# Finer-grained spilling and stacking of the split Q and K parts on the sync queue, with the front and tail steps of all engines moved by a slot

A Trainium2 kernel in raw Bass, reviewed for correctness before it was run.

## The reference

~~~python
import numpy as np
import jax
import jax.numpy as jnp
def _softmax(x, axis=-1):
    return jax.nn.softmax(x, axis=axis)
def _gelu(x):
    return jax.nn.gelu(x, approximate=True)
def _silu(x):
    return jax.nn.silu(x)
def _sigmoid(x):
    return jax.nn.sigmoid(x)
def _layernorm(x, axis=-1, eps=1e-05):
    m = jnp.mean(x, axis=axis, keepdims=True)
    v = jnp.var(x, axis=axis, keepdims=True)
    return (x - m) / jnp.sqrt(v + eps)
def _scatter_add(tgt, idx, src, axis=0):
    return tgt.at[idx].add(src)
def _segment_sum(src, seg, n):
    return jax.ops.segment_sum(src, seg, n)
kernel_name = 'mk_macaron_d1_jaxref_r8_c0410f'
def setup_inputs(seed: int=0):
    np.random.seed(seed)
    _w = jnp.asarray
    def _L0_attn_setup():
        import jax, jax.numpy as jnp
        import numpy as np
        DIM = 128
        N_HEADS = 16
        HEAD_DIM = DIM // N_HEADS
        HIDDEN = 352
        WINDOW_PER_SIDE = 128
        EPS = 1e-05
        THETA = 10000.0
        def rope_cos_sin(seqlen, head_dim):
            freqs = 1.0 / THETA ** (jnp.arange(0, head_dim, 2, dtype=jnp.float32) / head_dim)
            t = jnp.arange(seqlen, dtype=jnp.float32)
            ang = jnp.outer(t, freqs)
            return (jnp.cos(ang), jnp.sin(ang))
        def apply_rope(x, cos, sin):
            xr = x[..., 0::2]
            xi = x[..., 1::2]
            c = cos[None, :, None, :]
            s = sin[None, :, None, :]
            or_ = xr * c - xi * s
            oi_ = xr * s + xi * c
            return jnp.stack([or_, oi_], axis=-1).reshape(x.shape)
        def layernorm(x, g, b):
            mu = jnp.mean(x, axis=-1, keepdims=True)
            var = jnp.mean(jnp.square(x - mu), axis=-1, keepdims=True)
            return (x - mu) * jax.lax.rsqrt(var + EPS) * g + b
        def attention(x, wq, wk, wv, wo):
            b, s, _ = x.shape
            scale = HEAD_DIM ** (-0.5)
            q = (x @ wq).reshape(b, s, N_HEADS, HEAD_DIM)
            k = (x @ wk).reshape(b, s, N_HEADS, HEAD_DIM)
            v = (x @ wv).reshape(b, s, N_HEADS, HEAD_DIM)
            cos, sin = rope_cos_sin(s, HEAD_DIM)
            q = apply_rope(q, cos, sin)
            k = apply_rope(k, cos, sin)
            i = jnp.arange(s)[:, None]
            j = jnp.arange(s)[None, :]
            mask = (j <= i) & (i - j <= WINDOW_PER_SIDE)
            scores = jnp.einsum('bqhd,bkhd->bhqk', q, k) * scale
            scores = jnp.where(mask[None, None], scores, jnp.finfo(scores.dtype).min)
            probs = jax.nn.softmax(scores, axis=-1)
            out = jnp.einsum('bhqk,bkhd->bqhd', probs, v).reshape(b, s, -1)
            return out @ wo
        def ffn(x, w1, w2, w3):
            return jax.nn.silu(x @ w1) * (x @ w3) @ w2
        key = jax.random.key(seed)
        ks = jax.random.split(key, 9)
        sd = 0.02
        x = jax.random.normal(ks[0], (4, 256, DIM), dtype=jnp.float32)
        wq = jax.random.normal(ks[1], (DIM, DIM), dtype=jnp.float32) * sd
        wk = jax.random.normal(ks[2], (DIM, DIM), dtype=jnp.float32) * sd
        wv = jax.random.normal(ks[3], (DIM, DIM), dtype=jnp.float32) * sd
        wo = jax.random.normal(ks[4], (DIM, DIM), dtype=jnp.float32) * sd
        w1 = jax.random.normal(ks[5], (DIM, HIDDEN), dtype=jnp.float32) * sd
        w2 = jax.random.normal(ks[6], (HIDDEN, DIM), dtype=jnp.float32) * sd
        w3 = jax.random.normal(ks[7], (DIM, HIDDEN), dtype=jnp.float32) * sd
        ln1_g = jnp.ones((DIM,), jnp.float32)
        ln1_b = jnp.zeros((DIM,), jnp.float32)
        ln2_g = jnp.ones((DIM,), jnp.float32)
        ln2_b = jnp.zeros((DIM,), jnp.float32)
        return dict(x=x, wq=wq, wk=wk, wv=wv, wo=wo, w1=w1, w2=w2, w3=w3, ln1_g=ln1_g, ln1_b=ln1_b, ln2_g=ln2_g, ln2_b=ln2_b)
    _L0_attn_in = _L0_attn_setup()
    def _L0_ffn_setup():
        import jax, jax.numpy as jnp
        import numpy as np
        INPUT_SIZE = 128
        OUTPUT_SIZE = 128
        key = jax.random.key(seed)
        kx, kt, kp, ktn, kpn = jax.random.split(key, 5)
        x = jax.random.normal(kx, (8, 256, INPUT_SIZE), dtype=jnp.float32)
        theta = jax.random.normal(kt, (INPUT_SIZE, OUTPUT_SIZE), dtype=jnp.float32) * 0.02
        phi = jax.random.normal(kp, (INPUT_SIZE, OUTPUT_SIZE), dtype=jnp.float32) * 0.02
        theta_noise = jax.random.normal(ktn, (INPUT_SIZE, OUTPUT_SIZE), dtype=jnp.float32) * 0.01
        phi_noise = jax.random.normal(kpn, (INPUT_SIZE, OUTPUT_SIZE), dtype=jnp.float32) * 0.01
        return {'x': x, 'theta': theta, 'phi': phi, 'theta_noise': theta_noise, 'phi_noise': phi_noise}
    _L0_ffn_in = _L0_ffn_setup()
    _d = {'L0_attn_x': _L0_attn_in['x'], 'L0_attn_wq': _L0_attn_in['wq'], 'L0_attn_wk': _L0_attn_in['wk'], 'L0_attn_wv': _L0_attn_in['wv'], 'L0_attn_wo': _L0_attn_in['wo'], 'L0_attn_w1': _L0_attn_in['w1'], 'L0_attn_w2': _L0_attn_in['w2'], 'L0_attn_w3': _L0_attn_in['w3'], 'L0_attn_ln1_g': _L0_attn_in['ln1_g'], 'L0_attn_ln1_b': _L0_attn_in['ln1_b'], 'L0_attn_ln2_g': _L0_attn_in['ln2_g'], 'L0_attn_ln2_b': _L0_attn_in['ln2_b'], 'L0_ffn_theta': _L0_ffn_in['theta'], 'L0_ffn_phi': _L0_ffn_in['phi'], 'L0_ffn_theta_noise': _L0_ffn_in['theta_noise'], 'L0_ffn_phi_noise': _L0_ffn_in['phi_noise']}
    _x0 = _d['L0_attn_x']
    _d['L0_attn_x'] = jax.random.normal(jax.random.fold_in(jax.random.key(seed), 1), (8, 512, 128), dtype=_x0.dtype)
    del _x0
    return _d
def reference(L0_attn_x, L0_attn_wq, L0_attn_wk, L0_attn_wv, L0_attn_wo, L0_attn_w1, L0_attn_w2, L0_attn_w3, L0_attn_ln1_g, L0_attn_ln1_b, L0_attn_ln2_g, L0_attn_ln2_b, L0_ffn_theta, L0_ffn_phi, L0_ffn_theta_noise, L0_ffn_phi_noise):
    def _L0_attn_ref(x, wq, wk, wv, wo, w1, w2, w3, ln1_g, ln1_b, ln2_g, ln2_b):
        import jax, jax.numpy as jnp
        import numpy as np
        DIM = 128
        N_HEADS = 16
        HEAD_DIM = DIM // N_HEADS
        HIDDEN = 352
        WINDOW_PER_SIDE = 128
        EPS = 1e-05
        THETA = 10000.0
        def rope_cos_sin(seqlen, head_dim):
            freqs = 1.0 / THETA ** (jnp.arange(0, head_dim, 2, dtype=jnp.float32) / head_dim)
            t = jnp.arange(seqlen, dtype=jnp.float32)
            ang = jnp.outer(t, freqs)
            return (jnp.cos(ang), jnp.sin(ang))
        def apply_rope(x, cos, sin):
            xr = x[..., 0::2]
            xi = x[..., 1::2]
            c = cos[None, :, None, :]
            s = sin[None, :, None, :]
            or_ = xr * c - xi * s
            oi_ = xr * s + xi * c
            return jnp.stack([or_, oi_], axis=-1).reshape(x.shape)
        def layernorm(x, g, b):
            mu = jnp.mean(x, axis=-1, keepdims=True)
            var = jnp.mean(jnp.square(x - mu), axis=-1, keepdims=True)
            return (x - mu) * jax.lax.rsqrt(var + EPS) * g + b
        def attention(x, wq, wk, wv, wo):
            b, s, _ = x.shape
            scale = HEAD_DIM ** (-0.5)
            q = (x @ wq).reshape(b, s, N_HEADS, HEAD_DIM)
            k = (x @ wk).reshape(b, s, N_HEADS, HEAD_DIM)
            v = (x @ wv).reshape(b, s, N_HEADS, HEAD_DIM)
            cos, sin = rope_cos_sin(s, HEAD_DIM)
            q = apply_rope(q, cos, sin)
            k = apply_rope(k, cos, sin)
            i = jnp.arange(s)[:, None]
            j = jnp.arange(s)[None, :]
            mask = (j <= i) & (i - j <= WINDOW_PER_SIDE)
            scores = jnp.einsum('bqhd,bkhd->bhqk', q, k) * scale
            scores = jnp.where(mask[None, None], scores, jnp.finfo(scores.dtype).min)
            probs = jax.nn.softmax(scores, axis=-1)
            out = jnp.einsum('bhqk,bkhd->bqhd', probs, v).reshape(b, s, -1)
            return out @ wo
        def ffn(x, w1, w2, w3):
            return jax.nn.silu(x @ w1) * (x @ w3) @ w2
        h = x + attention(layernorm(x, ln1_g, ln1_b), wq, wk, wv, wo)
        out = h + ffn(layernorm(h, ln2_g, ln2_b), w1, w2, w3)
        return out
    def _L0_ffn_ref(x, theta, phi, theta_noise, phi_noise):
        import jax, jax.numpy as jnp
        import numpy as np
        INPUT_SIZE = 128
        OUTPUT_SIZE = 128
        real = jnp.einsum('bti,io->bto', x, jnp.cos(theta + theta_noise))
        imag = jnp.einsum('bti,io->bto', x, jnp.sin(phi + phi_noise))
        return jnp.sqrt(real * real + imag * imag)
    x = L0_attn_x
    x = x + 0.5 * _L0_ffn_ref(_layernorm(x, axis=-1), L0_ffn_theta, L0_ffn_phi, L0_ffn_theta_noise, L0_ffn_phi_noise)
    x = x + _L0_attn_ref(_layernorm(x, axis=-1), L0_attn_wq, L0_attn_wk, L0_attn_wv, L0_attn_wo, L0_attn_w1, L0_attn_w2, L0_attn_w3, L0_attn_ln1_g, L0_attn_ln1_b, L0_attn_ln2_g, L0_attn_ln2_b)
    x = x + 0.5 * _L0_ffn_ref(_layernorm(x, axis=-1), L0_ffn_theta, L0_ffn_phi, L0_ffn_theta_noise, L0_ffn_phi_noise)
    return x
_drawn_inputs = setup_inputs
def setup_inputs(seed=0):
    import zlib
    import numpy as np
    out = dict(_drawn_inputs(seed))
    spreads = {'L0_attn_ln1_g': (1.0, 0.6),
     'L0_attn_ln1_b': (0.0, 0.8),
     'L0_attn_ln2_g': (1.0, 0.6),
     'L0_attn_ln2_b': (0.0, 0.8)}
    factors = {'L0_attn_wq': 8.0,
     'L0_attn_wk': 8.0,
     'L0_attn_wv': 8.0,
     'L0_attn_wo': 8.0,
     'L0_attn_w1': 8.0,
     'L0_attn_w2': 8.0,
     'L0_attn_w3': 8.0,
     'L0_ffn_theta': 8.0,
     'L0_ffn_theta_noise': 8.0}
    for name, (base, spread) in spreads.items():
        noise = np.random.default_rng([zlib.crc32(name.encode()), seed]).standard_normal(out[name].shape)
        drawn = base * np.exp(spread * noise) if base else spread * noise
        out[name] = jnp.asarray(drawn.astype(out[name].dtype))
    for name, factor in factors.items():
        out[name] = (out[name] * factor).astype(out[name].dtype)
    return out
~~~

## The kernel before

This version passed the check below.

Parts that the change does not touch are left out, as marked.

~~~python
import math
import concourse.bass as bass
import concourse.mybir as mybir
import numpy as np
from contextlib import ExitStack
FP32 = mybir.dt.float32
BF16 = mybir.dt.bfloat16
ALU = mybir.AluOpType
ACT = mybir.ActivationFunctionType
AX = mybir.AxisListType.X
BATCH, SEQ, DIM = 8, 512, 128
HEADS = 16
HD = DIM // HEADS
HIDDEN = 352
P = 128
TILES = SEQ // P
PAIRS = HEADS // 2
QUADS = HEADS // 4
CHUNKS = [(0, 128), (128, 128), (256, 96)]
EPS = 1e-5
TINY = 1e-19
THETA = 10000.0
SCALE = HD ** -0.5
NEG = -1e30
SLOTS_Q = (0, 0, 0, 1, 1, 2)
SLOTS_K = (0, 1, 2, 0, 1, 0)
SPLIT_ROWS = 16 * len(SLOTS_Q)
SHIFT_ROWS = SPLIT_ROWS + 1
K_DMAS, Q_DMAS = 16 * 3, 16 * 12
A_USES = 7
MAX_AT = ((0, 1), (2,), (3,), (4,), (5,), (6,), (), ())
UNITS = 2 * 4 * QUADS
def build(nc, x, cos_t, sin_t, wq, wk, wv, wo, w1, w2, w3, g1, b1, g2, b2,
          theta, phi, theta_n, phi_n, out):
    ctx = ExitStack()
    with ctx:
        def sb(name, shape, dt=FP32):
            return ctx.enter_context(nc.sbuf_tensor(name, shape, dt))
        def sem(name):
            return ctx.enter_context(nc.semaphore(name))
# ... lines 41 to 77 left out
        vaug = sb("vaug", [P, 2, TILES, HEADS, 32])
        qz = sb("qz", [P, 2, PAIRS, 2, SEQ], BF16)
        ks = sb("ks", [P, 2, PAIRS, SEQ], BF16)
        mx = sb("mx", [P, 2, 2, 2, TILES])
# ... lines 82 to 106 left out
        s_ps = ctx.enter_context(nc.psum_tensor("s_ps", [P, 3, 512], FP32))
        a_ps = ctx.enter_context(nc.psum_tensor("a_ps", [P, 2, 512], FP32))
        o_ps = ctx.enter_context(nc.psum_tensor("o_ps", [P, 512], FP32))
        f_ps = ctx.enter_context(nc.psum_tensor("f_ps", [P, 512], FP32))
        t_ps = ctx.enter_context(nc.psum_tensor("t_ps", [P, 512], FP32))
# ... lines 112 to 145 left out
        roped_ready = sem("roped_ready")
        high_ready = sem("high_ready")
        resid_q = sem("resid_q")
        resid_k = sem("resid_k")
        mid_ready = sem("mid_ready")
        low_q = sem("low_q")
        low_k = sem("low_k")
        q_spilled = sem("q_spilled")
        k_spilled = sem("k_spilled")
        k_stacked = sem("k_stacked")
        q_stacked = sem("q_stacked")
        max_scores = sem("max_scores")
        max_done = sem("max_done")
# ... lines 159 to 163 left out
        masked = sem("masked")
        pv_done = sem("pv_done")
        o_out = sem("o_out")
        oT_mm = sem("oT_mm")
# ... lines 168 to 195 left out
        q_dram = nc.dram_tensor("q_dram", (3, P, SEQ), BF16).ap()
        k_dram = nc.dram_tensor("k_dram", (PAIRS, 3, 16, SEQ), BF16).ap()
        block = ctx.enter_context(nc.Block())
        N_WEIGHTS = 18
        last = BATCH - 1
        def wait_alone(eng, s, n):
            eng.wait_ge(s, n)
            eng.sem_inc(waits_passed, 1)
        def batches(eng, front, body, tail):
            front(0, 0)
            body(0, 0, True, False)
            with eng.Fori(0, (BATCH - 2) // 2) as pair:
                body(2 * pair + 1, 1, True, True)
                body(2 * pair + 2, 0, True, True)
            body(last, last % 2, False, True)
            tail(last, last % 2)
        @block.sync
        def _(sp):
            for dst, src in (
                (raw[:, 0, :], theta), (raw[:, 1, :], theta_n), (raw[:, 2, :], phi), (raw[:, 3, :], phi_n),
                (wqk[:, 0, :], wq), (wqk[:, 2, :], wk), (wv_sb[:, :], wv), (cos_sb[:, :], cos_t),
                (sin_sb[:, :], sin_t), (wo_sb[:, :], wo), (w1_sb[:, :], w1), (w3_sb[:, :], w3),
                (w2_sb[:, 0:2, :], w2[0:256, :].rearrange("(c p) d -> p c d", p=P)),
                (w2_sb[0:96, 2, :], w2[256:352, :]),
                (gb[:, 0:1], g1), (gb[:, 1:2], b1), (gb[:, 2:3], g2), (gb[:, 3:4], b2),
            ):
                sp.dma_start(dst, src).then_inc(weights_in, 16)
            sp.sem_inc(stored, 16)
            def load_x(f, p):
                if not (isinstance(f, int) and f < 2):
                    wait_alone(sp, x1_ready, f - 1)
                sp.dma_start(xt[:, p, :, :], x[f].rearrange("(t p) d -> p t d", p=P)).then_inc(x_in, 16)
            def stack(f, p):
                if not (isinstance(f, int) and f < 1):
                    wait_alone(sp, q_stacked, Q_DMAS * f)
                    wait_alone(sp, k_stacked, K_DMAS * f)
                for part, (s, n) in enumerate(((high_ready, 2 * f + 1), (mid_ready, 2 * f + 1), (low_q, f + 1))):
                    sp.wait_ge(s, n)
                    sp.dma_start(q_dram[part], parts[:, 0, part, :]).then_inc(q_spilled, 16)
                wait_alone(sp, q_spilled, 48 * (f + 1))
                if not (isinstance(f, int) and f < 2):
                    sp.wait_ge(pv_done, 16 * (f - 1))
                for j, part in enumerate(SLOTS_Q):
                    for g in range(2):
                        src = q_dram[part].rearrange("(s g d) n -> g d s n", g=2, d=HD)
                        sp.dma_start(qz[16 * j + 8 * g:16 * j + 8 * g + 8, p, :, g, :], src[g]).then_inc(q_stacked, 16)
                for part, (s, n) in enumerate(((high_ready, 2 * f + 2), (mid_ready, 2 * f + 2), (low_k, f + 1))):
                    sp.wait_ge(s, n)
                    sp.dma_start(k_dram[:, part], parts[:, 1, part, :]).then_inc(k_spilled, 16)
                sp.wait_ge(k_spilled, 48 * (f + 1))
                for row, n in ((0, 3), (48, 2), (80, 1)):
                    sp.dma_start(ks[row:row + 16 * n, p, :, :],
                                 k_dram[:, 0:n].rearrange("s a r n -> (a r) s n")).then_inc(k_stacked, 16)
            def store(w):
                wait_alone(sp, x3_ready, w + 1)
                sp.dma_start(out[w].rearrange("(t p) d -> p t d", p=P), x3[:, :, :]).then_inc(stored, 16)
            def step(f, p):
                stack(f, p)
                if not (isinstance(f, int) and f == last):
                    load_x(f + 1, 1 - p)
                if not (isinstance(f, int) and f < 2):
                    store(f - 2)
            load_x(0, 0)
            step(0, 0)
            step(1, 1)
            with sp.Fori(1, BATCH // 2 - 1) as pair:
                step(2 * pair, 0)
                step(2 * pair + 1, 1)
            step(BATCH - 2, 0)
            step(last, 1)
            store(BATCH - 2)
            store(last)
            sp.wait_ge(stored, 16 * BATCH + 16)
        @block.gpsimd
        def _(pool):
            for n, (t, v) in enumerate(((ident, 0.0), (ident_b, 0.0), (band_mask, 0.0), (causal_mask, 0.0))):
                nc.gpsimd.memset(t[:], v).then_inc(consts_made, 1)
            pool.wait_ge(consts_made, 4)
            nc.gpsimd.memset(ks[96:128, :, :, :], 1.0).then_inc(masks_made, 1)
            pool.wait_ge(masks_made, 1)
            for t in (ident, ident_b):
                nc.gpsimd.affine_select(out=t[:, :], in_=t[:, :], compare_op=ALU.not_equal, fill=1.0, base=0,
                                        pattern=[[-1, P]], channel_multiplier=1).then_inc(masks_made, 1)
            nc.gpsimd.affine_select(out=causal_mask[:], in_=causal_mask[:], compare_op=ALU.is_ge, fill=NEG, base=0,
                                    pattern=[[0, 4], [-1, P]], channel_multiplier=1).then_inc(masks_made, 1)
            nc.gpsimd.affine_select(out=band_mask[:], in_=band_mask[:], compare_op=ALU.is_ge, fill=NEG, base=0,
                                    pattern=[[0, 2], [1, 2 * P]], channel_multiplier=-1).then_inc(consts_made, 1)
            pool.wait_ge(consts_made, 5)
            nc.gpsimd.affine_select(out=band_mask[:], in_=band_mask[:], compare_op=ALU.is_ge, fill=NEG, base=P,
                                    pattern=[[0, 2], [-1, 2 * P]], channel_multiplier=1).then_inc(masks_made, 1)
            def norm(dst, src, negm, rs, done):
                for t in range(TILES):
                    ins = nc.gpsimd.tensor_scalar(dst[:, t, :], src[:, t, :], negm[:, t:t + 1], rs[:, t:t + 1],
                                                  ALU.add, ALU.mult)
                ins.then_inc(done, 1)
# ... lines 291 to 301 left out
            def f_resid_q(f):
                pool.wait_ge(high_ready, 2 * f + 1)
                nc.gpsimd.tensor_tensor(resid[:, 0, :], roped[:, 0, :], parts[:, 0, 0, :], ALU.subtract).then_inc(resid_q, 1)
            def f_low_q(f):
                pool.wait_ge(mid_ready, 2 * f + 1)
                pool.wait_ge(resid_q, f + 1)
                nc.gpsimd.tensor_tensor(parts[:, 0, 2, :], resid[:, 0, :], parts[:, 0, 1, :], ALU.subtract).then_inc(low_q, 1)
            def mask(b, s):
                kt = s % 4
# ... lines 311 to 328 left out
                pool.wait_ge(x2_rstd, w + 1)
                wait_alone(pool, x2_negm, w + 1)
                norm(n3, x2, t_negm[:, 1], t_rs[:, 1], n3_ready)
            def first(f, p):
                f_n0(f, p)
                f_yn(f, p)
                f_rope(f, 0)
                f_resid_q(f)
                f_low_q(f)
                f_rope(f, 1)
            def body(b, p, has_front, has_tail):
                f, w = b + 1, b - 1
                for h in range(UNITS):
                    if h % 2 == 1:
                        mask(b, h // 2)
                    if has_front:
                        if h == 1:
                            f_n0(f, 1 - p)
                        if h == 11:
                            f_yn(f, 1 - p)
                        if h == 15:
                            f_rope(f, 0)
                        if h == 17:
                            f_resid_q(f)
                            f_rope(f, 1)
                        if h == 19:
                            f_low_q(f)
                    if has_tail:
                        if h == 9:
                            t_n2(w)
                        if h in (14, 16, 18):
                            t_u(w, (h - 14) // 2)
                        if h == 24:
                            t_n3(w)
            def tail(w, p):
                t_n2(w)
                for c in range(3):
                    t_u(w, c)
                t_n3(w)
            batches(pool, first, body, tail)
        @block.scalar
        def _(act):
            act.sem_inc(tail_act, 3)
            act.wait_ge(angles, 6)
            nc.scalar.activation(spec_w[:, 0:P], ang[:, 0, :], ACT.Sin).then_inc(spec_ready, 1)
            nc.scalar.activation(spec_w[:, P:2 * P], ang[:, 1, :], ACT.Sin).then_inc(spec_ready, 1)
            act.preload_act_table_set("natural_log_exp_and_others")
            def rsqrt(dst, tmp, var, lnsem, done, n):
                nc.scalar.activation(tmp, var, ACT.Ln, bias=eps_ap[:, 0:1]).then_inc(lnsem, 1)
                act.wait_ge(lnsem, n)
                nc.scalar.activation(dst, tmp, ACT.Exp, scale=-0.5).then_inc(done, 1)
            def magnitude(dst, tmp, z, lnsem, done, n):
                nc.scalar.activation(tmp, z, ACT.Ln, bias=eps_ap[:, 1:2]).then_inc(lnsem, 1)
                act.wait_ge(lnsem, n)
                nc.scalar.activation(dst, tmp, ACT.Exp, scale=0.5, bias=eps_ap[:, 2:3]).then_inc(done, 1)
            def f_rs0(f):
                act.wait_ge(x_mv, f + 1)
                rsqrt(f_rs[:, 0, :], f_ln[:, 0, :], f_mv[:, 0, :, 1], x_lnvar, x_rstd, f + 1)
            def f_n0T(f):
                act.wait_ge(front_mm, 9 * f + 1)
                nc.scalar.activation(n0T[:, :], f_ps[:, :], ACT.Copy).then_inc(front_act, 1)
            def f_square(f, half):
                act.wait_ge(front_mm, 9 * f + 2 + half)
                nc.scalar.activation(f_sq[:, 2 * half:2 * half + 2, :].rearrange("p t n -> p (t n)"), f_ps[:, :],
                                     ACT.Square).then_inc(front_act, 1)
# ... lines 394 to 402 left out
            def f_high(f, i):
                act.wait_ge(roped_ready, 2 * f + i + 1)
                if not (isinstance(f, int) and f < 1):
                    act.wait_ge(k_spilled if i else q_spilled, 48 * f)
                nc.scalar.activation(parts[:, i, 0, :], roped[:, i, :], ACT.Copy).then_inc(high_ready, 1)
            def f_mid(f, i):
                act.wait_ge(resid_k if i else resid_q, f + 1)
                nc.scalar.activation(parts[:, i, 1, :], resid[:, i, :], ACT.Copy).then_inc(mid_ready, 1)
            def maxT(a, c):
                act.wait_ge(maxT_mm, 4 * a + c + 1)
                if not (isinstance(a, int) and 4 * a + c < 2):
                    act.wait_ge(shift_in, 16 * (4 * a + c - 1))
                nc.scalar.activation(mxT[:, c % 2, :], a_ps[0:16, 1, 0:P], ACT.Copy, scale=-1.0).then_inc(maxT_out, 1)
            def shift(a, p, c):
                act.wait_ge(maxT_out, 4 * a + c + 1)
                dst = qz[SPLIT_ROWS:SHIFT_ROWS, p, 2 * c:2 * c + 2, :, :].rearrange("o s g n -> o (s g n)")
                act.dma_start(dst, mxT[:, c % 2, :]).then_inc(shift_in, 16)
            def exp(b, v):
                kt = (v % 8) // 2
                act.wait_ge(scores, 32 * b + v + 1)
                if not (isinstance(b, int) and 16 * b + v // 2 < 4):
                    act.wait_ge(pv_done, 16 * b + v // 2 - 3)
                n = 2 * P if kt < 3 else P
                bank = s_ps[:, v % 3, 0:2 * n].rearrange("p (g n) -> p g n", g=2)
                nc.scalar.activation(prob[:, (v // 2) % 4, v % 2, :, 0:n], bank, ACT.Exp, scale=SCALE).then_inc(exp_done, 1)
            def o_copy(b, c):
                act.wait_ge(pv_done, 16 * b + 4 * c + 4)
                nc.scalar.activation(o_sb[:, :], o_ps[:, :], ACT.Copy).then_inc(o_out, 1)
            def t_rs0(w):
# ... lines 432 to 444 left out
            def t_n3T(w):
                act.wait_ge(tail_mm, 13 * w + 11)
                nc.scalar.activation(n3T[:, :], t_ps[:, :], ACT.Copy).then_inc(tail_act, 1)
            def t_square(w, half):
                act.wait_ge(tail_mm, 13 * w + 12 + half)
                nc.scalar.activation(t_sq[:, 2 * half:2 * half + 2, :].rearrange("p t n -> p (t n)"), t_ps[:, :],
# ... lines 451 to 454 left out
            def first(f, p):
                f_rs0(f)
                f_n0T(f)
                f_square(f, 0)
                f_square(f, 1)
                f_mag1(f)
                f_rs1(f)
                f_rs2(f)
                f_high(f, 0)
                f_mid(f, 0)
                f_high(f, 1)
                f_mid(f, 1)
                maxT(f, 0)
                shift(f, p, 0)
            def body(b, p, has_front, has_tail):
                f, w = b + 1, b - 1
                for h in range(UNITS):
                    exp(b, h)
                    if h == 2 and has_tail:
                        o_copy(w, 3)
                    if h in (10, 18, 26):
                        o_copy(b, h // 8 - 1)
                    if h in (6, 14, 22):
                        maxT(b, h // 8 + 1)
                        shift(b, p, h // 8 + 1)
                    if h == 30 and has_front:
                        maxT(f, 0)
                        shift(f, 1 - p, 0)
                    if has_tail:
                        if h == 8:
                            t_rs0(w)
                        if h in (13, 15, 17):
                            t_sig(w, (h - 13) // 2)
                        if h == 23:
                            t_rs1(w)
                        if h == 25:
                            t_n3T(w)
                        if h in (26, 27):
                            t_square(w, h - 26)
                        if h == 29:
                            t_mag2(w)
                    if has_front:
                        if h == 0:
                            f_rs0(f)
                        if h == 2:
                            f_n0T(f)
                        if h in (3, 4):
                            f_square(f, h - 3)
                        if h == 6:
                            f_mag1(f)
                        if h == 9:
                            f_rs1(f)
                        if h == 10:
                            f_rs2(f)
                        if h == 16:
                            f_high(f, 0)
                        if h == 18:
                            f_high(f, 1)
                            f_mid(f, 0)
                        if h == 20:
                            f_mid(f, 1)
            def tail(w, p):
                o_copy(w, 3)
                t_rs0(w)
                for c in range(3):
                    t_sig(w, c)
                t_rs1(w)
                t_n3T(w)
                t_square(w, 0)
                t_square(w, 1)
                t_mag2(w)
            batches(act, first, body, tail)
        @block.vector
        def _(dve):
            nc.vector.memset(qz[:], 0.0).then_inc(consts_dve, 1)
            nc.vector.memset(vaug[:], 1.0).then_inc(consts_dve, 1)
            for i, v in enumerate((EPS, TINY, math.log(0.5), 1.0)):
                nc.vector.memset(eps_ap[:, i:i + 1], v).then_inc(consts_dve, 1)
            dve.wait_ge(weights_in, 16 * N_WEIGHTS)
            nc.vector.tensor_tensor(ang[:, 0, :], raw[:, 0, :], raw[:, 1, :], ALU.add).then_inc(angles, 1)
            nc.vector.tensor_tensor(ang[:, 1, :], raw[:, 2, :], raw[:, 3, :], ALU.add).then_inc(angles, 1)
# ... lines 536 to 551 left out
            for i in (0, 2):
                src = wqk[:, i, :].rearrange("p (j e) -> p j e", e=2)
                dst = wqk[:, i + 1, :].rearrange("p (j e) -> p j e", e=2)
                nc.vector.tensor_scalar(dst[:, :, 0], src[:, :, 1], -1.0, None, ALU.mult).then_inc(rot_ready, 1)
                nc.vector.tensor_copy(dst[:, :, 1], src[:, :, 0]).then_inc(rot_ready, 1)
            def stats(src, st, mv, negm, s_st, s_mv, s_neg, n):
                for t in range(TILES):
                    ins = nc.vector.bn_stats(st[:, t, :], src[:, t, :])
                ins.then_inc(s_st, 1)
                wait_alone(dve, s_st, n)
# ... lines 562 to 593 left out
            def f_rot(f, i, j):
                dve.wait_ge(front_mm, 9 * f + 5 + 2 * i + j)
                nc.vector.tensor_tensor(rot[:, i, j, :], f_ps[:, :], (sin_sb if j else cos_sb)[:, :], ALU.mult).then_inc(front_dve, 1)
            def f_v(f, p):
                dve.wait_ge(front_mm, 9 * f + 9)
                if not (isinstance(f, int) and f < 2):
                    dve.wait_ge(pv_done, 16 * (f - 1))
                nc.vector.tensor_copy(vaug[:, p, :, :, 0:HD].rearrange("p t h d -> p (t h) d"),
                                      f_ps[:, :].rearrange("p (a d) -> p a d", d=HD)).then_inc(front_dve, 1)
            def f_resid_k(f):
                dve.wait_ge(high_ready, 2 * f + 2)
                nc.vector.tensor_tensor(resid[:, 1, :], roped[:, 1, :], parts[:, 1, 0, :], ALU.subtract).then_inc(resid_k, 1)
            def f_low_k(f):
                dve.wait_ge(mid_ready, 2 * f + 2)
                nc.vector.tensor_tensor(parts[:, 1, 2, :], resid[:, 1, :], parts[:, 1, 1, :], ALU.subtract).then_inc(low_k, 1)
            def amax(a, c, j):
                dve.wait_ge(max_scores, A_USES * (4 * a + c) + j + 1)
                bank = a_ps[:, j % 2, :]
                if j == 0:
                    dst = mx[:, c % 2, :, :, 0]
                    src = bank.rearrange("p (s g n) -> p s g n", s=2, g=2)
                else:
                    t, pr = (j + 1) // 2, (j + 1) % 2
                    dst, src = mx[:, c % 2, pr, :, t], bank.rearrange("p (g n) -> p g n", g=2)
                nc.vector.tensor_reduce(dst, src, AX, ALU.max).then_inc(max_done, 1)
            def o_norm(b, c):
                dve.wait_ge(oT_mm, 4 * b + c + 1)
                oT = o_ps[:, :].rearrange("p (t h n) -> p t h n", t=TILES, h=4)
                nc.vector.reciprocal(rden[:, :, :], oT[:, :, :, HD]).then_inc(den_done, 1)
                dve.wait_ge(den_done, 4 * b + c + 1)
                if c == 0 and not (isinstance(b, int) and b < 1):
                    dve.wait_ge(tail_mm, 13 * (b - 1) + 1)
                for t in range(TILES):
                    dst = attn[:, t, 32 * c:32 * c + 32].rearrange("p (h d) -> p h d", h=4)
                    ins = nc.vector.tensor_tensor(dst, oT[:, t, :, 0:HD],
                                                  rden[:, t, :].unsqueeze(2).to_broadcast([P, 4, HD]), ALU.mult)
                ins.then_inc(attn_done, 1)
            def t_attnT(w):
# ... lines 632 to 665 left out
                nc.vector.tensor_tensor(x3[:, :, :], x2[:, :, :], t_z[:, :, :], ALU.add).then_inc(x3_ready, 1)
            def first(f, p):
                f_stats0(f, p)
                f_x1(f, p)
                f_x1b(f, p)
                f_vy(f)
                f_y(f, p)
                f_rs2(f)
                f_n1T(f)
                f_rot(f, 0, 0)
                f_rot(f, 0, 1)
                f_rot(f, 1, 0)
                f_rot(f, 1, 1)
                f_v(f, p)
                f_resid_k(f)
                f_low_k(f)
                for j in range(A_USES):
                    amax(f, 0, j)
            def body(b, p, has_front, has_tail):
                f, w = b + 1, b - 1
                for h in range(UNITS):
                    c, k = divmod(h, 8)
                    if h == 0 and has_front:
                        f_stats0(f, 1 - p)
                    if c < 3 or has_front:
                        for j in MAX_AT[k]:
                            amax(*((b, c + 1) if c < 3 else (f, 0)), j)
                    if h == 3 and has_tail:
                        o_norm(w, 3)
                    if h in (11, 19, 27):
                        o_norm(b, h // 8 - 1)
                    if has_tail:
                        if h == 5:
                            t_attnT(w)
                        if h == 7:
                            t_h(w, 1 - p)
                        if h == 11:
                            t_n2T(w)
                        if h in (12, 13, 14):
                            t_up(w, h - 12)
                        if h in (15, 17, 19):
                            t_gate(w, (h - 15) // 2)
                        if h == 22:
                            t_x2(w)
                        if h == 28:
                            t_z2(w)
                        if h == 30:
                            t_x3(w)
                    if has_front:
                        if h == 5:
                            f_x1(f, 1 - p)
                        if h == 8:
                            f_x1b(f, 1 - p)
                        if h == 9:
                            f_vy(f)
                            f_y(f, 1 - p)
                        if h == 10:
                            f_rs2(f)
                        if h == 12:
                            f_n1T(f)
                        if h in (13, 14, 15, 16):
                            f_rot(f, (h - 13) // 2, (h - 13) % 2)
                        if h == 17:
                            f_v(f, 1 - p)
                        if h == 19:
                            f_resid_k(f)
                        if h == 21:
                            f_low_k(f)
            def tail(w, p):
                o_norm(w, 3)
                t_attnT(w)
                t_h(w, p)
                t_n2T(w)
                for c in range(3):
                    t_up(w, c)
                for c in range(3):
                    t_gate(w, c)
                t_x2(w)
                t_z2(w)
                t_x3(w)
            batches(dve, first, body, tail)
        @block.tensor
        def _(pe):
# ... lines 749 to 753 left out
            pe.wait_ge(spec_ready, 2)
            def transposes(dst, src, done):
                for t in range(TILES):
                    ins = nc.tensor.transpose(dst[:, t * P:(t + 1) * P], src[:, t, :], ident[:, :])
                ins.then_inc(done, 1)
            def spectral(dst, srcT, half, done):
# ... lines 760 to 764 left out
            def f_T0(f):
                pe.wait_ge(n0_ready, f + 1)
                if not (isinstance(f, int) and f < 1):
                    pe.wait_ge(front_dve, 6 * f)
                transposes(f_ps, n0, front_mm)
            def f_spec(f, half):
                pe.wait_ge(front_act, 3 * f + 1 + half)
                spectral(f_ps, n0T, half, front_mm)
# ... lines 773 to 784 left out
            def amax(a, p, c, j):
                quad = 4 * a + c
                if c == 0 and j == 0:
                    pe.wait_ge(k_stacked, K_DMAS * (a + 1))
                    pe.wait_ge(q_stacked, Q_DMAS * (a + 1))
                first_ever = isinstance(a, int) and a == 0 and c == 0
                if j >= 2 or (j == 0 and not first_ever):
                    pe.wait_ge(max_done, A_USES * quad + max(j - 1, 0))
                if j == 1 and not first_ever:
                    pe.wait_ge(maxT_out, quad)
                bank = a_ps[:, j % 2, :]
                if j == 0:
                    mm(bank, ident_b[:, :], causal_mask[:].rearrange("p h n -> p (h n)"), start=True, stop=True)
                    for hh in range(4):
                        pr, g = 2 * c + hh // 2, hh % 2
                        ins = mm(bank[:, hh * P:(hh + 1) * P], qz[0:SPLIT_ROWS, p, pr, g, 0:P],
                                 ks[0:SPLIT_ROWS, p, pr, 0:P], start=False, stop=True, skip_group_check=True)
                else:
                    t, pr = (j + 1) // 2, 2 * c + (j + 1) % 2
                    mm(bank, ident_b[:, :], band_mask[:].rearrange("p h n -> p (h n)"), start=True, stop=True)
                    for g in range(2):
                        ins = mm(bank[:, g * 2 * P:(g + 1) * 2 * P], qz[0:SPLIT_ROWS, p, pr, g, t * P:(t + 1) * P],
                                 ks[0:SPLIT_ROWS, p, pr, (t - 1) * P:(t + 1) * P], start=False, stop=True,
                                 skip_group_check=True)
# ... lines 809 to 813 left out
            def score(b, p, v):
                c, kt, pr = v // 8, (v % 8) // 2, 2 * (v // 8) + v % 2
                if v % 8 == 0:
                    pe.wait_ge(shift_in, 16 * (4 * b + c + 1))
                if not (isinstance(b, int) and 32 * b + v < 3):
                    pe.wait_ge(exp_done, 32 * b + (v - 2 if v > 1 else v - 1))
                n = 2 * P if kt < 3 else P
                mm(s_ps[:, v % 3, 0:2 * n], ks[0:SHIFT_ROWS, p, pr, kt * P:(kt + 1) * P],
                   qz[0:SHIFT_ROWS, p, pr, :, kt * P:kt * P + n], start=True, stop=True).then_inc(scores, 1)
            def pv(b, p, s):
                c, kt = divmod(s, 4)
                pe.wait_ge(masked, 16 * b + s + 1)
                if kt == 0 and not (isinstance(b, int) and 4 * b + c < 1):
                    pe.wait_ge(attn_done, 4 * b + c)
                n = 2 * P if kt < 3 else P
                for hh in range(4):
                    ins = mm(o_ps[32 * hh:32 * hh + 32, kt * P:kt * P + n], vaug[:, p, kt, 4 * c + hh, :],
                             prob[:, s % 4, hh // 2, hh % 2, 0:n], start=(kt == 0), stop=(kt == 3),
                             skip_group_check=True)
                ins.then_inc(pv_done, 1)
            def oT(b, c):
                pe.wait_ge(o_out, 4 * b + c + 1)
                for t in range(TILES):
                    ins = nc.tensor.transpose(o_ps[:, t * P:(t + 1) * P], o_sb[:, t * P:(t + 1) * P], ident[:, :])
                ins.then_inc(oT_mm, 1)
            def t_attn(w):
                pe.wait_ge(attn_done, 4 * w + 4)
                pe.wait_ge(tail_act, 3 * w + 3)
                transposes(t_ps, attn, tail_mm)
            def t_wo(w):
                pe.wait_ge(tail_dve, 10 * w + 1)
                for t in range(TILES):
# ... lines 846 to 851 left out
            def t_ffn(w, i):
                at, r = CHUNKS[i % 3]
                pe.wait_ge(tail_dve, 10 * w + 3 + i)
                mm(t_ps[0:r, :], (w3_sb if i >= 3 else w1_sb)[:, at:at + r], n2T[:, :], start=True, stop=True).then_inc(tail_mm, 1)
            def t_w2(w, half):
                if half == 0:
                    pe.wait_ge(tail_dve, 10 * w + 9)
                for t in (2 * half, 2 * half + 1):
                    for c, (_, r) in enumerate(CHUNKS):
                        ins = mm(t_ps[:, t * P:(t + 1) * P], gated[0:r, c, t * P:(t + 1) * P], w2_sb[0:r, c, :],
                                 start=(c == 0), stop=(c == 2))
                if half == 1:
                    ins.then_inc(tail_mm, 1)
            def t_n3(w):
                pe.wait_ge(n3_ready, w + 1)
                pe.wait_ge(tail_dve, 10 * w + 10)
                transposes(t_ps, n3, tail_mm)
            def t_spec(w, half):
                pe.wait_ge(tail_act, 3 * w + 4 + half)
                spectral(t_ps, n3T, half, tail_mm)
            def first(f, p):
                f_T0(f)
                f_spec(f, 0)
                f_spec(f, 1)
                f_T1(f)
                for i in range(4):
                    f_proj(f, i)
                f_v(f)
                for j in range(A_USES):
                    amax(f, p, 0, j)
                maxT(f, 0)
            def body(b, p, has_front, has_tail):
                f, w = b + 1, b - 1
                for h in range(UNITS):
                    c, k = divmod(h, 8)
                    uses = MAX_AT[k] if c < 3 or has_front else ()
                    a = (b, p, c + 1) if c < 3 else (f, 1 - p, 0)
                    score(b, p, h)
                    if k == 6 and (c < 3 or has_front):
                        maxT(a[0], a[2])
                    for j in uses[0:1]:
                        amax(*a, j)
                    if h == 3 and has_tail:
                        oT(w, 3)
                    if h in (11, 19, 27):
                        oT(b, h // 8 - 1)
                    if has_tail:
                        if h == 5:
                            t_attn(w)
                        if h == 6:
                            t_wo(w)
                        if h == 11:
                            t_n2(w)
                        if h in (12, 13, 14):
                            t_ffn(w, h - 12)
                        if h in (15, 17, 19):
                            t_ffn(w, 3 + (h - 15) // 2)
                        if h in (20, 21):
                            t_w2(w, h - 20)
                        if h == 25:
                            t_n3(w)
                        if h in (26, 27):
                            t_spec(w, h - 26)
                    for j in uses[1:]:
                        amax(*a, j)
                    if has_front:
                        if h == 2:
                            f_T0(f)
                        if h in (3, 4):
                            f_spec(f, h - 3)
                        if h == 12:
                            f_T1(f)
                        if h in (13, 14, 15, 16):
                            f_proj(f, h - 13)
                        if h == 17:
                            f_v(f)
                    if h == 1 and has_tail:
                        pv(w, 1 - p, 15)
                    if h % 2 == 1 and h >= 5:
                        s = (h - 3) // 2
                        if s % 4 == 1:
                            pv(b, p, s - 1)
                        if s % 4 != 0:
                            pv(b, p, s)
            def tail(w, p):
                pv(w, p, 15)
                oT(w, 3)
                t_attn(w)
                t_wo(w)
                t_n2(w)
                for i in range(6):
                    t_ffn(w, i)
                t_w2(w, 0)
                t_w2(w, 1)
                t_n3(w)
                t_spec(w, 0)
                t_spec(w, 1)
            batches(pe, first, body, tail)
_INS = ['L0_attn_x', 'L0_attn_wq', 'L0_attn_wk', 'L0_attn_wv', 'L0_attn_wo', 'L0_attn_w1', 'L0_attn_w2', 'L0_attn_w3',
        'L0_attn_ln1_g', 'L0_attn_ln1_b', 'L0_attn_ln2_g', 'L0_attn_ln2_b', 'L0_ffn_theta', 'L0_ffn_phi',
        'L0_ffn_theta_noise', 'L0_ffn_phi_noise']
def rope_tables():
    freqs = (1.0 / np.float32(THETA) ** (np.arange(0, HD, 2, dtype=np.float32) / np.float32(HD))).astype(np.float32)
    angle = np.outer(freqs, np.arange(SEQ, dtype=np.float32)).astype(np.float32)
    rows = np.tile(np.repeat(angle, 2, axis=0), (HEADS, 1))
    return np.cos(rows).astype(np.float32), np.sin(rows).astype(np.float32)
def kernel(**inputs):
# ... lines 959 to 962 left out
    def give(name, a):
        arrays[name] = a
        aps[name] = nc.dram_tensor(name, a.shape, mybir.dt.from_np(a.dtype), kind="ExternalInput").ap()
    for name in _INS:
        a = np.ascontiguousarray(inputs[name])
        give(name, a.reshape(DIM, 1) if a.ndim == 1 else a)
    cos_t, sin_t = rope_tables()
    give("cos_table", cos_t)
    give("sin_table", sin_t)
    out = nc.dram_tensor("out", (BATCH, SEQ, DIM), FP32, kind="ExternalOutput").ap()
# ... lines 973 to 978 left out
~~~

## The change

The change starts stacking each bfloat16 part of Q and K as soon as that part has been spilled to DRAM, instead of waiting for all three parts. The spills and stacks of Q and K are interleaved on the sync engine so that transfers overlap the computation of the remaining residuals. The front and tail steps of the software pipeline are also moved by one slot on several engines, so that each consumer sits closer behind its producer and the in-order queues stall less.

~~~diff
--- before.py
+++ after.py
@@ -228,25 +228,38 @@
             def stack(f, p):
                 if not (isinstance(f, int) and f < 1):
                     wait_alone(sp, q_stacked, Q_DMAS * f)
                     wait_alone(sp, k_stacked, K_DMAS * f)
-                for part, (s, n) in enumerate(((high_ready, 2 * f + 1), (mid_ready, 2 * f + 1), (low_q, f + 1))):
+                def spill_q(part, s, n):
                     sp.wait_ge(s, n)
                     sp.dma_start(q_dram[part], parts[:, 0, part, :]).then_inc(q_spilled, 16)
-                wait_alone(sp, q_spilled, 48 * (f + 1))
-                if not (isinstance(f, int) and f < 2):
-                    sp.wait_ge(pv_done, 16 * (f - 1))
-                for j, part in enumerate(SLOTS_Q):
-                    for g in range(2):
-                        src = q_dram[part].rearrange("(s g d) n -> g d s n", g=2, d=HD)
-                        sp.dma_start(qz[16 * j + 8 * g:16 * j + 8 * g + 8, p, :, g, :], src[g]).then_inc(q_stacked, 16)
-                for part, (s, n) in enumerate(((high_ready, 2 * f + 2), (mid_ready, 2 * f + 2), (low_k, f + 1))):
+                def spill_k(part, s, n):
                     sp.wait_ge(s, n)
                     sp.dma_start(k_dram[:, part], parts[:, 1, part, :]).then_inc(k_spilled, 16)
-                sp.wait_ge(k_spilled, 48 * (f + 1))
-                for row, n in ((0, 3), (48, 2), (80, 1)):
+                def stack_q(part):
+                    wait_alone(sp, q_spilled, 48 * f + 16 * (part + 1))
+                    if part == 0 and not (isinstance(f, int) and f < 2):
+                        sp.wait_ge(pv_done, 16 * (f - 1))
+                    src = q_dram[part].rearrange("(s g d) n -> g d s n", g=2, d=HD)
+                    for j in range(len(SLOTS_Q)):
+                        for g in range(2) if SLOTS_Q[j] == part else ():
+                            sp.dma_start(qz[16 * j + 8 * g:16 * j + 8 * g + 8, p, :, g, :], src[g]).then_inc(q_stacked, 16)
+                def stack_k(row, n):
+                    sp.wait_ge(k_spilled, 48 * f + 16 * n)
                     sp.dma_start(ks[row:row + 16 * n, p, :, :],
                                  k_dram[:, 0:n].rearrange("s a r n -> (a r) s n")).then_inc(k_stacked, 16)
+                spill_q(0, high_ready, 2 * f + 1)
+                stack_q(0)
+                spill_k(0, high_ready, 2 * f + 2)
+                spill_q(1, mid_ready, 2 * f + 1)
+                stack_q(1)
+                spill_q(2, low_q, f + 1)
+                spill_k(1, mid_ready, 2 * f + 2)
+                stack_q(2)
+                stack_k(80, 1)
+                stack_k(48, 2)
+                spill_k(2, low_k, f + 1)
+                stack_k(0, 3)
             def store(w):
                 wait_alone(sp, x3_ready, w + 1)
                 sp.dma_start(out[w].rearrange("(t p) d -> p t d", p=P), x3[:, :, :]).then_inc(stored, 16)
             def step(f, p):
@@ -357,9 +370,9 @@
                         if h == 9:
                             t_n2(w)
                         if h in (14, 16, 18):
                             t_u(w, (h - 14) // 2)
-                        if h == 24:
+                        if h == 25:
                             t_n3(w)
             def tail(w, p):
                 t_n2(w)
                 for c in range(3):
@@ -484,24 +497,24 @@
                         if h == 8:
                             t_rs0(w)
                         if h in (13, 15, 17):
                             t_sig(w, (h - 13) // 2)
-                        if h == 23:
+                        if h == 24:
                             t_rs1(w)
-                        if h == 25:
+                        if h == 26:
                             t_n3T(w)
-                        if h in (26, 27):
-                            t_square(w, h - 26)
-                        if h == 29:
+                        if h in (27, 28):
+                            t_square(w, h - 27)
+                        if h == 30:
                             t_mag2(w)
                     if has_front:
                         if h == 0:
                             f_rs0(f)
-                        if h == 2:
+                        if h == 3:
                             f_n0T(f)
-                        if h in (3, 4):
-                            f_square(f, h - 3)
-                        if h == 6:
+                        if h in (4, 5):
+                            f_square(f, h - 4)
+                        if h == 7:
                             f_mag1(f)
                         if h == 9:
                             f_rs1(f)
                         if h == 10:
@@ -694,11 +707,11 @@
                         o_norm(w, 3)
                     if h in (11, 19, 27):
                         o_norm(b, h // 8 - 1)
                     if has_tail:
-                        if h == 5:
+                        if h == 4:
                             t_attnT(w)
-                        if h == 7:
+                        if h == 6:
                             t_h(w, 1 - p)
                         if h == 11:
                             t_n2T(w)
                         if h in (12, 13, 14):
@@ -706,14 +719,14 @@
                         if h in (15, 17, 19):
                             t_gate(w, (h - 15) // 2)
                         if h == 22:
                             t_x2(w)
-                        if h == 28:
+                        if h == 29:
                             t_z2(w)
-                        if h == 30:
+                        if h == 31:
                             t_x3(w)
                     if has_front:
-                        if h == 5:
+                        if h == 6:
                             f_x1(f, 1 - p)
                         if h == 8:
                             f_x1b(f, 1 - p)
                         if h == 9:
@@ -895,31 +908,32 @@
                         oT(w, 3)
                     if h in (11, 19, 27):
                         oT(b, h // 8 - 1)
                     if has_tail:
-                        if h == 5:
-                            t_attn(w)
-                        if h == 6:
-                            t_wo(w)
                         if h == 11:
                             t_n2(w)
                         if h in (12, 13, 14):
                             t_ffn(w, h - 12)
                         if h in (15, 17, 19):
                             t_ffn(w, 3 + (h - 15) // 2)
                         if h in (20, 21):
                             t_w2(w, h - 20)
-                        if h == 25:
+                        if h == 26:
                             t_n3(w)
-                        if h in (26, 27):
-                            t_spec(w, h - 26)
+                        if h in (27, 28):
+                            t_spec(w, h - 27)
                     for j in uses[1:]:
                         amax(*a, j)
+                    if has_tail:
+                        if h == 4:
+                            t_attn(w)
+                        if h == 5:
+                            t_wo(w)
                     if has_front:
-                        if h == 2:
+                        if h == 3:
                             f_T0(f)
-                        if h in (3, 4):
-                            f_spec(f, h - 3)
+                        if h in (4, 5):
+                            f_spec(f, h - 4)
                         if h == 12:
                             f_T1(f)
                         if h in (13, 14, 15, 16):
                             f_proj(f, h - 13)
~~~

## The check

The check is the build for the chip, then a run in the instruction-level simulator with its race detector on. The run must end, and the outputs must be finite and agree with the reference within bounds. The ways it can end:

A. it passes
B. a data race: two accesses to the same memory (SBUF, PSUM or DRAM) that nothing orders, a PSUM bank conflict among them
C. a semaphore race: a wait that different increments can meet, or an increment or clear that is not ordered with a wait and can change what the wait sees
D. deadlock or hang: instructions wait on each other for ever, whether the build finds the cycle, the simulator stops, or the run times out
E. NaN or inf turns up in an output or on the way
F. wrong values: finite, but they differ from the reference by more than the check allows
G. a read of memory that was never written or still holds another tile's data, or an access out of bounds
H. the build refuses the kernel: no space, an operand or instruction that the hardware rules do not allow, or a check of the builder such as low-precision accumulation
I. the chip stops the program with an error

## The review, before the run

**Counts on the sync engine.** `SLOTS_Q` holds part 0 three times, part 1 twice and part 2 once. `stack_q` therefore issues 6 + 4 + 2 = 12 DMAs, which matches `Q_DMAS = 16 * 12`. `stack_k` issues three, which matches `K_DMAS`. The row ranges 80:96, 48:80 and 0:48 are the old ones.

**DRAM and SBUF reuse.** `q_dram` and `k_dram` are rewritten only after `wait_alone(sp, q_stacked, Q_DMAS * f)` and its K twin, both full totals. `parts` is rewritten only after `f_high` waits for `48 * f`, again a total. `qz` and `ks` of a slot are rewritten after `pv_done >= 16 * (f - 1)`, and sync program order carries that wait to the later stacks. `stack_q(0)` now runs earlier, but `high_ready` still descends from DVE rotation work issued after the `qz` memset.

**q_spilled.** `spill_q(0)` is followed by a wait for 48f+16 before `spill_q(1)` is issued. That one is followed by a wait for 48f+32 before `spill_q(2)`. Only one Q spill is ever in flight, so each threshold has one meaning.

**k_spilled.** This is the least trustworthy place. The order is `spill_k(0, ...)`, `spill_q(1, ...)`, `stack_q(1)`, `spill_q(2, ...)`, `spill_k(1, ...)`, `stack_q(2)`, then `stack_k(80, 1)`. That last step waits with `sp.wait_ge(k_spilled, 48 * f + 16 * n)` and n = 1.

For f = 0 the threshold is 16, yet two DMAs that each add 16 have been issued. Nothing waited on `k_spilled` between them. The wait can be met by spill 0, by spill 1, or by a mixture of their engine increments, while `k_dram[:, 0]` is what `stack_k(80, 1)` reads.

The gate on `spill_k(1)` is `mid_ready >= 2f+2`. It follows from ACT and DVE reading `parts` and `roped`, and says nothing about spill 0 having landed.

Waiting for the later `spill_q(1)` on the same queue does not close this formally. The Trainium skill's page "DMA: Bandwidth & Descriptors" says completion is not FIFO per issuing engine, and warns against two in-flight DMAs sharing one semaphore with a partial wait. In simulated time spill 0 very likely lands first, so values should be right. A detector that treats one queue's DMAs as ordered would accept the wait.

`stack_k(48, 2)` waits for 32 with exactly two spills issued, and `stack_k(0, 3)` for 48 with three. Both are totals and safe. The old code had one total wait.

**Deadlock, front chain.** `f_T0` is at PE 3, `f_n0T` at ACT 3, `f_spec` at PE 4 and 5, and `f_square` at ACT 4 and 5. Then come `f_x1` at DVE 6, `f_mag1` at ACT 7 and `f_x1b` at DVE 8. Each producer precedes its consumer, and `front_mm` still counts nine per batch.

**Deadlock, early tail.** `o_norm(w, 3)` is at DVE 3, `t_attn` at PE 4, `t_attnT` at DVE 4, `t_wo` at PE 5, `t_h` at DVE 6 and `t_rs0` at ACT 8. No cycle is found.

**Deadlock, late tail.** `t_x2` is at DVE 22, `t_rs1` at ACT 24, `t_n3` at Pool 25 and PE 26, and `t_n3T` at ACT 26. Then come `t_spec` and `t_square` at 27 and 28, `t_z2` at DVE 29, `t_mag2` at ACT 30 and `t_x3` at DVE 31. `maxT(f, 0)` on ACT 30 needs DVE's `amax` at 29, which comes before `t_z2`. No cycle.

**Sync order.** Waiting for `high_ready` 2f+2 before spilling the Q mid part blocks nobody, since ACT waits only on the previous batch's spills.

**PSUM.** `t_attn` waits for `tail_act >= 3w+3`, the last ACT reads of `t_ps`. `t_n3` waits for `tail_dve >= 10w+10`. `f_T0` waits for `front_dve >= 6f`. The order inside each bank is unchanged.

**DVE order.** `t_h` now precedes `f_x1`. It still precedes `f_x1b` and `f_y`. Their bodies are partly hidden, which leaves a small doubt.

**Build and numerics.** Shapes, dtypes and arithmetic are unchanged, and `for g in range(2) if ... else ()` is valid Python.

Chances: A 26%, B 8%, C 58%, D 3%, E 1%, F 2%, G 1%, H 1%, I 0%.

Forecast: C

## The result

The version failed with a semaphore race.

~~~text
SemaphoreRace: SP (I-101) waits for semaphore $142 k_spilled >= 16, which can be met by SP (I-83) (incremented it to 16) and also by SP (I-95) (incremented it to 32): on hardware the wait may pass after either.
~~~

## The repair

A later version passed the same check. Against the failing version:

~~~diff
--- before.py
+++ after.py
@@ -246,22 +246,22 @@
                 def stack_k(row, n):
                     sp.wait_ge(k_spilled, 48 * f + 16 * n)
                     sp.dma_start(ks[row:row + 16 * n, p, :, :],
                                  k_dram[:, 0:n].rearrange("s a r n -> (a r) s n")).then_inc(k_stacked, 16)
                 spill_q(0, high_ready, 2 * f + 1)
                 stack_q(0)
                 spill_k(0, high_ready, 2 * f + 2)
                 spill_q(1, mid_ready, 2 * f + 1)
                 stack_q(1)
+                stack_k(80, 1)
                 spill_q(2, low_q, f + 1)
                 spill_k(1, mid_ready, 2 * f + 2)
                 stack_q(2)
-                stack_k(80, 1)
                 stack_k(48, 2)
                 spill_k(2, low_k, f + 1)
                 stack_k(0, 3)
             def store(w):
                 wait_alone(sp, x3_ready, w + 1)
                 sp.dma_start(out[w].rearrange("(t p) d -> p t d", p=P), x3[:, :, :]).then_inc(stored, 16)
             def step(f, p):
                 stack(f, p)
                 if not (isinstance(f, int) and f == last):
~~~

## Which parts matter

Each of these was run through the same check:

- only the part of the repair at lines 255 to 255 (from `spill_q(2, low_q, f + 1)`) of the failing version: read memory that it had not written, or went out of bounds ("RuntimeError: Attempt to read data for sbuf tensor ks (id: 45) accessed memory that's partially uninitialized")
- only the part of the repair at lines 258 to 258 (from `stack_k(80, 1)`) of the failing version: deadlocked ("DeadlockException: Deadlock detected! / simulate(): machine quiescent with 17 timeline(s) still parked — deadlock: /   core 0 I-110: parked on SemWait { wait: SyncWait { sync_type: semaphore, id: 143, ant_name: Some("k_stacked"), wait_mode: sem_ge_imm, wait_value: Some(48), wait_reg: None }, receive_overhead_ns: 0 }")

## Why

**The fault.** In the sync engine's new `stack`, the calls run in this order: `spill_k(0, high_ready, 2 * f + 2)`, `spill_q(1, ...)`, `stack_q(1)`, `spill_q(2, ...)`, `spill_k(1, mid_ready, 2 * f + 2)`, `stack_q(2)`, then `stack_k(80, 1)`.

That last call begins with `sp.wait_ge(k_spilled, 48 * f + 16 * n)` with n = 1. By then two spills of 16 each have been issued on `k_spilled`, and no wait on `k_spilled` stands between them. The DMA that follows reads `k_dram[:, 0:1]`, which only the first spill writes.

**The message.** A threshold of 16 equals 48f + 16n only for f = 0 and n = 1, so the waiter I-101 belongs to `stack_k(80, 1)` of `step(0, 0)`. The increment to 16 (I-83) is `spill_k(0)` and the increment to 32 (I-95) is `spill_k(1)`.

The distance agrees. From the DMA of `spill_k(0)` to that of `spill_k(1)`, the code issues a wait and a DMA, a wait with its `sem_inc`, four Q stacks, a wait and a DMA, and a wait and a DMA. That is twelve instructions.

Later batches have the same shape, with 48f + 16 against increments up to 48f + 32. The reported message covers only f = 0.

**What does not order the two spills.** `spill_k(1)` waits for `mid_ready`, which descends from ACT and DVE reading `roped` and `parts`. The wait for `q_spilled` in `stack_q(1)` is about another transfer. Neither settles for the detector which spill has met the wait for `k_spilled`.

**Why the neighbouring waits hold.** `stack_k(48, 2)` waits for 48f + 32 when exactly two K spills are out, and `stack_k(0, 3)` for 48f + 48 when three are. Each is the total issued so far. On the Q side, each `stack_q` waits for its part before the next Q spill is issued.

**The repair.** `stack_k(80, 1)` moves up to just after `stack_q(1)`. The wait for 48f + 16 is then reached with `spill_k(0)` as the only K spill outstanding. `spill_k(1)` comes later on the same engine, so it cannot be issued until that wait has passed. The previous batch's 48f was already confirmed by its `stack_k(0, 3)`. This is a cure: the threshold now has one meaning. The price is that SP waits for the K spill before it issues `spill_q(2)`.

**The two halves.** Both are needed, because together they are one move.

- Line 255 alone adds the early call and keeps the late one. Four K stacks of 16 are then issued per batch. `k_stacked` can reach 48 from two copies of rows 80:96 plus rows 48:80, before `stack_k(0, 3)` has landed. PE's `pe.wait_ge(k_stacked, K_DMAS * (a + 1))` may then pass while rows 0:48 of `ks` are unwritten. This agrees with the reported read of partly uninitialised `ks`.
- Line 258 alone removes the late call without adding the early one. The two K stacks of `stack(0, 0)` come first and add 32. After them in code stand SP's `wait_alone(sp, k_stacked, K_DMAS * f)` at the top of `stack(1, 1)` and PE's first `amax` wait, both for 48. The next increments of `k_stacked` lie behind SP's own wait, so nothing can supply them. The parked wait for `k_stacked` 48 fits. The text does not say which of the two I-110 is.

The slot moves on Pool, ACT, DVE and PE have nothing to do with the fault, since the repair leaves them alone and passes.

**Not settled.** No run shows wrong data from the ambiguous wait. With line 255 alone, the uninitialised read stopped the run, but only after the first batch's remaining late wait had passed without a report.

## On a chip

It would do harm if `stack_k(80, 1)` could copy part-0 rows of `k_dram` that have not landed yet into `ks`, giving wrong scores without an error. The worry rests on the Trainium skill's page "DMA: Bandwidth & Descriptors", which says that when two DMAs in flight share a semaphore, a wait for the first one's count can be filled by the second one's increments. Here the completed wait for `spill_q(1)`, issued after `spill_k(0)` on the same queue and spread over all 16 engines, excludes it, since by the same page an engine's increment lands only after every earlier write from that engine.

## The review in hindsight

The review forecast C and named the line, the threshold and both increments. The deciding step was counting what had been issued before each wait: "For f = 0 the threshold is 16, yet two DMAs that each add 16 have been issued. Nothing waited on `k_spilled` between them." The tool's message gives the same threshold and the same two spills, as increments to 16 and to 32.

It also tested the two things that look like ordering, the `mid_ready` gate and the later `spill_q(1)` on the same queue, and rejected both. The contrast with `stack_k(48, 2)` and `stack_k(0, 3)`, whose thresholds are totals, isolated the one bad call.

Its remark that spill 0 "very likely lands first" fits the increments in the message. Its conclusion that "values should be right" was never tested, since the run stopped at the race.

## What to carry to other kernels

When one total wait is split into stepwise waits on a DMA semaphore, count at each wait how many increments can already have been issued. A threshold below that total may be met by a later DMA's increments, so check that the next increment cannot be issued before the wait has passed. Issue order on one queue, or a completed wait on another transfer, does not by itself show which DMA supplied the count. When such a wait is moved together with its DMA, move the pair once: a duplicate lets a reader's total be met early, and an omission leaves it unmet.
